# A change to a kernel

A Trainium2 kernel in raw Bass. Each change is traced through the code before it is run; then its result is given, and at the end why.

## The kernel

This version passes the check below. Parts that the changes do not touch are left out, as marked.

~~~python
from contextlib import ExitStack
import concourse.bass as bass
from concourse import mybir
F32 = mybir.dt.float32
BF16 = mybir.dt.bfloat16
ALU = mybir.AluOpType
ACT = mybir.ActivationFunctionType
AX_X = mybir.AxisListType.X
NG = 32
NB = 2
S = 128
D = 256
T = NB * S
EPS = 1e-5
LT = 3
LA = 2
BIG = 3.0e38
NPROJ = 1288
class Engine:
    def __init__(self, sem):
        self.sem, self.n, self.q, self.met = sem, 0, [], {}
    def wait(self, tokens):
        for sem, value in tokens:
            if self.met.get(id(sem), 0) < value:
                self.met[id(sem)] = value
                self.q.append(lambda e, s=sem, v=value: e.wait_ge(s, v))
    def op(self, fn, *tokens, last=True):
        self.wait(tokens)
        if not last:
            self.q.append(fn)
            return None
        self.n += 1
        self.q.append(lambda e: fn(e).then_inc(self.sem, 1))
        return (self.sem, self.n)
    def run(self, e):
        for f in self.q:
            f(e)
class Banks:
    def __init__(self, tiles):
        self.idle = [(t, None) for t in tiles]
    def take(self):
        tile, token = self.idle.pop(0)
        return tile, ([token] if token else [])
    def give(self, tile, token):
        self.idle.append((tile, token))
class Slots:
    def __init__(self, tiles):
        self.tiles, self.free = tiles, [[] for _ in tiles]
    def __getitem__(self, i):
        return self.tiles[i % len(self.tiles)]
    def readers(self, i):
        return self.free[i % len(self.tiles)]
    def read_by(self, i, tokens):
        self.free[i % len(self.tiles)] = list(tokens)
def merge(streams, weights):
    done = [0] * len(streams)
    live = [s is not None for s in streams]
    while any(live):
        i = min((k for k in range(len(streams)) if live[k]), key=lambda k: (done[k] + 0.5) / weights[k])
        try:
            next(streams[i])
            done[i] += 1
        except StopIteration:
            live[i] = False
    return done
def program(nc, a):
    with ExitStack() as ctx:
        def sb(name, shape, dt=F32):
            return ctx.enter_context(nc.sbuf_tensor(name, shape, dt))
        def sem(name):
            return ctx.enter_context(nc.semaphore(name))
        def slots(name, n, shape, dt=F32):
            return Slots([sb(f"{name}{i}", shape, dt) for i in range(n)])
        PE, DV, AC, GP, SP = (Engine(sem(f"s_{n}")) for n in ("pe", "dve", "act", "pool", "sp"))
        banks = Banks([ctx.enter_context(nc.psum_tensor(f"bank{i}", [128, 512], F32)) for i in range(8)])
        dma_sems = {}
        def dma(name, out, in_, *tokens):
            if name not in dma_sems:
                dma_sems[name] = [sem("d_" + name), 0]
            rec = dma_sems[name]
            SP.wait(tokens)
            if rec[1]:
                SP.wait([(rec[0], rec[1])])
            rec[1] += 16
            SP.q.append(lambda e, s=rec[0]: e.dma_start(out, in_).then_inc(s, 16))
            return (rec[0], rec[1])
        ident = sb("ident", [128, 128])
# ... lines 88 to 91 left out
        wq = sb("wq", [128, 2, 256])
        wk = sb("wk", [128, 2, 256])
        wv = sb("wv", [128, 2, 512])
        wk1 = sb("wk1", [128, 2, 256])
        wq1 = sb("wq1", [128, 2, 256])
        wo = sb("wo", [128, 2, 256])
        win = sb("win", [128, 2, NPROJ])
        wout = sb("wout", [128, 4, 256])
        pc = sb("pc", [128, 20])
# ... lines 101 to 103 left out
        h8 = sb("h8", [128, 3, 8])
# ... lines 105 to 112 left out
        vbias = sb("vbias", [128, 512], BF16)
        mhalf = sb("mhalf", [128, 1])
        kb = sb("kb", [128, 2, 2])
        bq1 = sb("bq1", [128, 2])
# ... lines 117 to 119 left out
        QT = slots("QT", 2, [128, 2, T])
        KT = slots("KT", 2, [128, 2, NB, 2, 128])
        V0 = slots("V0", 2, [128, NB, 16, 17])
        K1T = slots("K1T", 6, [128, 2, T])
        V1 = slots("V1", 6, [128, NB, 8, 33])
        PA = slots("PA", LT + 1, [128, 4, 128])
        PTA = slots("PTA", LA + 1, [128, 4, 128])
        PC_ = slots("PC", LT + 1, [128, 4, 128])
        PTC = slots("PTC", LA + 1, [128, 4, 128])
        X2 = slots("X2", 5, [128, NB, D])
        sta = slots("sta", 4, [128, 48])
        stb = slots("stb", 4, [128, 16])
        stn = slots("stn", 4, [128, 1])
        stc = slots("stc", 4, [128, 32])
        xa = slots("xa", 2, [128, 256])
        xn = slots("xn", 2, [128, 256])
        xnT = slots("xnT", 2, [128, 2, T])
        XP = slots("XP", 3, [128, NB, 131])
        ACC = slots("ACC", 4, [128, NB, 128])
        XC = slots("XC", 2, [128, 6, T])
        SZ = slots("SZ", 2, [128, 512])
        dts = sb("dts", [128, 8, 8 * NB])
        dtt = slots("dtt", 3, [128, 8 * NB])
        decT = slots("decT", 2, [8 * NB, 128])
        DB = slots("DB", 2, [128, 1024])
        L = slots("L", 2, [128, 8, 128])
        XH = slots("XH", 1, [128, 512])
        DX = slots("DX", 2, [128, 512])
        Y = slots("Y", 2, [128, 512])
        UT = slots("UT", 2, [128, 4, 128])
        xh = slots("xh", 2, [128, 256])
        HT = slots("HT", 2, [128, 2, T])
        Q1T = slots("Q1T", 2, [128, 2, T])
        oc = slots("oc", 2, [128, 256])
        OT = slots("OT", 1, [128, 2, 128])
        res = slots("res", 2, [128, 256])
        junk = sb("junk", [128, 512], BF16)
        scratch = nc.dram_tensor("dec_scratch", [NG, NB * 8 * 128], F32, kind="Internal").ap()
        s0, s1, s2 = UT[0][:, 0:2, :], UT[0][:, 2, :].bitcast(BF16), Y[0][:, 0:256]
        s0 = s0.rearrange("p a b -> p (a b)")
        def bcast(v, n):
            return v.rearrange("(a n) -> a n", a=1).to_broadcast([128, n])
# ... lines 162 to 164 left out
        t_pc = dma("c_pc", pc[:, :], a["pcols"])
# ... lines 166 to 170 left out
        def load(name, ring, g):
            if g < NG:
                loads[name, g] = dma(f"{name}{g % len(ring.tiles)}", ring[g][:, :, :], a[name][g], *ring.readers(g))
# ... lines 174 to 176 left out
        t_h8 = dma("c_h8", h8[:, :, :], a["heads"].rearrange("a (b c) -> a b c", b=3).to_broadcast([128, 3, 8]))
        t_bv = dma("c_bv", bvr[:, :], bcast(a["bv"], 256))
        t_mr = dma("c_mr", mrow[:, :], a["pad"].to_broadcast([128, 128]))
        t_gam = dma("c_gam", gam[:, :], bcast(a["gamma"], 256))
        t_bet = dma("c_bet", bet[:, :], bcast(a["beta"], 256))
# ... lines 182 to 184 left out
        t_wo = dma("w_wo", wo[:, :, :], a["wo"])
        t_ones = GP.op(lambda e: e.memset(onesb[:, :], 1.0))
        t_mh = GP.op(lambda e: e.memset(mhalf[:, :], -0.5))
        t_pad = []
        for i in range(3):
            t_pad.append(GP.op(lambda e, i=i: e.memset(XP[i][:, :, 0:3], 0.0)))
        for i in range(2):
            t_pad.append(GP.op(lambda e, i=i: e.memset(decT[i][:, 0:1], 0.0)))
            t_pad.append(GP.op(lambda e, i=i: e.memset(V0[i][:, :, :, 16:17], 1.0)))
        for i in range(6):
            t_pad.append(GP.op(lambda e, i=i: e.memset(V1[i][:, :, :, 32:33], 1.0)))
        t_id8 = [GP.op(lambda e, h=h: e.tensor_copy(id8[:, h, :], ident[:, :]), consts) for h in range(8)][-1]
        t_sq = DV.op(lambda e: e.tensor_scalar(sq[:, :], mi[:, :], 0.0, 0.25, ALU.not_equal, ALU.mult), t_mi)
        t_kb = DV.op(lambda e: e.tensor_scalar(kb[:, 0, :], pc[:, 2:4], par[:, 0:1], None, ALU.mult), t_pc, t_par)
# ... lines 199 to 203 left out
        def split3(src, n, dst, token):
            t = DV.op(lambda e: e.tensor_copy(s1[:, 0:n], src), token, t_sel)
            p = DV.op(lambda e: e.tensor_scalar(s0[:, 0:n], s1[:, 0:n], sel[:, 0:1], None, ALU.mult), t)
            r = DV.op(lambda e: e.tensor_tensor(s2[:, 0:n], src, s1[:, 0:n], ALU.subtract), t)
            for i in (1, 2):
                t = DV.op(lambda e: e.tensor_copy(s1[:, 0:n], s2[:, 0:n]), r, p)
                p = DV.op(lambda e, i=i: e.scalar_tensor_tensor(out=s0[:, 0:n], in0=s1[:, 0:n], scalar=sel[:, i:i + 1],
                                                                in1=s0[:, 0:n], op0=ALU.mult, op1=ALU.add), t, p)
                r = DV.op(lambda e: e.tensor_tensor(s2[:, 0:n], s2[:, 0:n], s1[:, 0:n], ALU.subtract), t)
            return DV.op(lambda e: e.tensor_copy(dst, s0[:, 0:n]), p, r)
# ... lines 214 to 227 left out
        bk, w = banks.take()
# ... lines 229 to 240 left out
        tok = {}
        def project(w_ap, src, m, *tokens):
            bk, free = banks.take()
            for k in range(2):
                t = PE.op(lambda e, k=k: e.matmul(bk[:, 0:T], w_ap[:, k, m * 128:(m + 1) * 128], src[:, k, :],
                                                  start=(k == 0), stop=(k == 1)), *tokens, *free, last=(k == 1))
            return bk, t
        def turns(bk, src, col, n, *tokens, last=True):
            for i in range(n):
                t = PE.op(lambda e, i=i: e.transpose(bk[:, col + i * 128:col + (i + 1) * 128], src(i), ident[:, :]),
                          *tokens, consts, last=(last and i == n - 1))
            return t
        def softmax_part(bk, t_s, ring, n, st, scale, tokens, mcol):
            P = ring[n]
            v = bk[:, :].rearrange("p (i k) -> p i k", i=4)
            mx = st[:, mcol:mcol + 4]
            t_m = DV.op(lambda e: e.tensor_reduce(mx, v, AX_X, ALU.max), t_s, *tokens)
            t_d = DV.op(lambda e: e.tensor_tensor(P[:, :, :], v, mx.unsqueeze(2).to_broadcast([128, 4, 128]),
                                                  ALU.subtract), t_m, *ring.readers(n))
            banks.give(bk, t_d)
            return lambda: AC.op(lambda e: e.activation(P[:, :, :], P[:, :, :], ACT.Exp, scale=scale), t_d)
        def layer_stats(src, st, c, token, *more):
            t = DV.op(lambda e: e.bn_stats(st[:, c + 2:c + 8], src), token, *more)
            t = DV.op(lambda e: e.bn_aggr(st[:, c:c + 2], st[:, c + 2:c + 8]), t)
            t = GP.op(lambda e: e.tensor_scalar(st[:, c + 1:c + 2], st[:, c + 1:c + 2], EPS, None, ALU.add), t)
            return GP.op(lambda e: e.tensor_tensor(st[:, c + 1:c + 2], st[:, c + 1:c + 2], mhalf[:, :], ALU.pow), t, t_mh)
        qa = [0]
        def stream_a1(g):
# ... lines 269 to 296 left out
            for b in range(NB):
# ... lines 298 to 304 left out
                AC.op(lambda e, bk=bk, b=b: e.activation(
                    V0[g][:, b, :, 0:16], bk[:, 0:256].rearrange("p (h d) -> p h d", h=16), ACT.Relu),
                    t, *t_pad, *V0.readers(g))
                t_v.append(AC.op(lambda e, bk=bk, b=b: e.activation(
                    V1[g][:, b, :, 0:32], bk[:, 256:512].rearrange("p (h d) -> p h d", h=8), ACT.Copy),
                    t, *V1.readers(g)))
                banks.give(bk, t_v[-1])
                yield
# ... lines 313 to 316 left out
        def stream_a2(g):
# ... lines 318 to 322 left out
            N = len(units)
            t_last = None
            for i in range(N + LT + LA):
# ... lines 326 to 338 left out
                if LT <= i < N + LT:
# ... lines 340 to 342 left out
                    P = PA[n]
# ... lines 344 to 352 left out
                if LT + LA <= i:
# ... lines 354 to 358 left out
                    for q in range(4):
                        hd = (q // 2) * 8 + 2 * j + q % 2
                        t = PE.op(lambda e, o=o, n=n, q=q, b=b, hd=hd: e.matmul(
                            o[:, hd * 17:hd * 17 + 17], PTA[n][:, q, :], V0[g][:, b, hd, :], start=True, stop=True),
                            pt_t[i - LT - LA], t_v[b], *free, last=(q == 3))
                    PTA.read_by(n, [t])
                    t_last = t
                    if j == 3:
                        yield
                        ns = g * NB + b
                        st = sta[ns]
                        ov = o[:, 0:272].rearrange("p (h d) -> p h d", h=16)
                        xv = xa[ns][:, :].rearrange("p (h d) -> p h d", h=16)
                        t = DV.op(lambda e, st=st, ov=ov: e.reciprocal(st[:, 16:32].unsqueeze(2), ov[:, :, 16:17]), t)
                        t = DV.op(lambda e, st=st, ov=ov, xv=xv: e.tensor_tensor(
# ... lines 374 to 396 left out
            qa[0] += N
        def stream_b1(g):
            t_r = []
            for b in range(NB):
# ... lines 401 to 519 left out
        def fetch(ns):
            g, b = ns // NB, ns % NB
            t_db[ns] = dma(f"db{ns % 2}", DB[ns][:, :], scratch[g, b * 1024:(b + 1) * 1024].rearrange(
                "(a n) -> a n", a=1).to_broadcast([128, 1024]), tok["scr", g], *DB.readers(ns))
        hv = lambda x: x.rearrange("p (h d) -> p h d", h=8)
        def first_half(ns):
# ... lines 526 to 534 left out
            t_dx = GP.op(lambda e: e.tensor_tensor(
                hv(DX[ns][:, :]), hv(XH[ns][:, :]),
                h8[:, 2, :].unsqueeze(2).to_broadcast([128, 8, 64]), ALU.mult), t, *DX.readers(ns))
            t_xd = GP.op(lambda e: e.tensor_tensor(
                hv(XH[ns][:, :]), hv(XH[ns][:, :]),
                dtt[g][:, b * 8:b * 8 + 8].unsqueeze(2).to_broadcast([128, 8, 64]), ALU.mult), t_dx, t_dt)
            t_l = DV.op(lambda e: e.tensor_tensor_scan(
# ... lines 542 to 554 left out
            if b == NB - 1:
                XC.read_by(g, [t_gm])
            yield
            bz, free = banks.take()
            for k in range(2):
                t_x = PE.op(lambda e, k=k: e.matmul(bz[:, :], xnT[g][:, k, ts], win[:, k, 0:512],
                                                    start=(k == 0), stop=(k == 1)), tok["xnT", g], *free,
                            last=(k == 1))
# ... lines 563 to 573 left out
            for h in range(8):
                t = PE.op(lambda e, h=h: e.matmul(
                    by[:, h * 64:h * 64 + 64], L[ns][:, h, :], XH[ns][:, h * 64:h * 64 + 64],
                    start=True, stop=True), t_m, t_xd, *free, last=(h == 7))
            L.read_by(ns, [t])
            XH.read_by(ns, [t])
# ... lines 580 to 590 left out
        def second_half(ns):
            g, b = ns // NB, ns % NB
            st = stb[ns]
            t_y = tok["y", ns]
            t = t_sqr = AC.op(lambda e: e.activation(junk[:, :], Y[ns][:, :], ACT.Square, accum_out=st[:, 1:2]),
                              t_y, (AC.sem, AC.n), *stb.readers(ns))
            t = GP.op(lambda e: e.tensor_scalar(st[:, 1:2], st[:, 1:2], 1.0 / 512, EPS, ALU.mult, ALU.add), t)
            t_r2 = GP.op(lambda e: e.tensor_tensor(st[:, 1:2], st[:, 1:2], mhalf[:, :], ALU.pow), t)
            bu, free = banks.take()
            t = turns(bu, lambda i: Y[ns][:, i * 128:(i + 1) * 128], 0, 4, t_y, *free)
            Y.read_by(ns, [t, t_sqr])
            t = AC.op(lambda e: e.activation(UT[ns][:, :, :], bu[:, :].rearrange(
                "p (k t) -> p k t", k=4), ACT.Copy), t, *UT.readers(ns))
            banks.give(bu, t)
            yield
            yield
            bo, free = banks.take()
            t_u = t
            for k in range(4):
                t = PE.op(lambda e, k=k: e.matmul(bo[:, 0:256], UT[ns][:, k, :], wout[:, k, :],
                                                  start=(k == 0), stop=(k == 3)), t_u, t_wo2, *free, last=(k == 3))
            UT.read_by(ns, [t])
            hh = X2[g][:, b, :]
            t = DV.op(lambda e: e.scalar_tensor_tensor(
                out=hh, in0=bo[:, 0:256], scalar=st[:, 1:2], in1=X2[g][:, b, :], op0=ALU.mult, op1=ALU.add),
                t, t_r2)
            banks.give(bo, t)
            t = layer_stats(hh, st, 2, t)
            yield
# ... lines 620 to 630 left out
            tok["h", g] = t
        def stream_b2(g):
            for b in range(NB):
                ns = g * NB + b
# ... lines 635 to 644 left out
        qc = [0]
        def stream_c(g):
# ... lines 647 to 654 left out
            units = [(p, j) for p in range(NB // 2) for j in range(4)]
            exp_t, pt_t, av = {}, {}, {}
            N = len(units)
            for i in range(N + LT + LA):
                if i < N:
                    p, j = units[i]
                    n = qc[0] + i
                    ns = g * (NB // 2) + p
                    bk, free = banks.take()
                    r3 = slice(32 * j, 32 * j + 3)
                    r = slice(32 * j, 32 * j + 32)
                    for q in range(4):
                        b, m = 2 * p + q // 2, q % 2
                        tt = slice(b * 128, (b + 1) * 128)
                        t_s = PE.op(lambda e, bk=bk, q=q, m=m, tt=tt, r=r: e.matmul(
                            bk[:, q * 128:(q + 1) * 128], Q1T[g][r, m, tt], K1T[g][r, m, tt],
                            start=(q == 0), stop=False), t_q, t_k1, *free, last=False)
                    t_s = PE.op(lambda e, bk=bk, r3=r3: e.matmul(bk[:, :], onesb[r3, :], maskb[r3, :, :].rearrange(
                        "p a k -> p (a k)"), start=False, stop=True), t_mb, t_ones)
                    late_exp = softmax_part(bk, t_s, PC_, n, stc[ns], 32 ** -0.5,
                                            stc.readers(ns) if j == 0 else [], 4 * j)
                    yield
                if LT <= i < N + LT:
                    n = qc[0] + i - LT
                    bk, free = banks.take()
                    P = PC_[n]
                    t = turns(bk, lambda q, P=P: P[:, q, :], 0, 4, exp_t[i - LT], *free)
                    PC_.read_by(n, [t])
                    t = AC.op(lambda e, bk=bk, n=n: e.activation(PTC[n][:, :, :], bk[:, :].rearrange(
                        "p (i k) -> p i k", i=4), ACT.Copy), t, *PTC.readers(n))
                    banks.give(bk, t)
                    pt_t[i - LT] = t
                    yield
                if i < N:
                    exp_t[i] = late_exp()
                if LT + LA <= i:
                    p, j = units[i - LT - LA]
                    n = qc[0] + i - LT - LA
                    if j == 0:
                        av = {b: banks.take() for b in (2 * p, 2 * p + 1)}
                    for q in range(4):
                        b, m = 2 * p + q // 2, q % 2
                        hd = 4 * m + j
                        o, free = av[b]
                        t = PE.op(lambda e, o=o, n=n, q=q, b=b, hd=hd: e.matmul(
                            o[:, hd * 33:hd * 33 + 33], PTC[n][:, q, :], V1[g][:, b, hd, :], start=True, stop=True),
                            pt_t[i - LT - LA], t_v[b], *free, last=(q == 3))
                    PTC.read_by(n, [t])
                    t_last = t
                    yield
                    if j == 3:
                        for b in (2 * p, 2 * p + 1):
                            ns = g * NB + b
                            o, _ = av[b]
                            st = stc[g * (NB // 2) + p]
                            rc = st[:, 16:24] if b % 2 == 0 else st[:, 24:32]
                            ov = o[:, 0:264].rearrange("p (h d) -> p h d", h=8)
                            xv = oc[ns][:, :].rearrange("p (h d) -> p h d", h=8)
                            t = DV.op(lambda e, rc=rc, ov=ov: e.reciprocal(rc.unsqueeze(2), ov[:, :, 32:33]),
                                      t_last)
                            t = DV.op(lambda e, rc=rc, ov=ov, xv=xv: e.tensor_tensor(
                                xv, ov[:, :, 0:32], rc.unsqueeze(2).to_broadcast([128, 8, 32]), ALU.mult),
                                t, *oc.readers(ns))
                            stc.read_by(g * (NB // 2) + p, [t])
                            banks.give(o, t)
                            yield
                            bt, free = banks.take()
                            t = turns(bt, lambda i, ns=ns: oc[ns][:, i * 128:(i + 1) * 128], 0, 2, t, *free)
                            oc.read_by(ns, [t])
                            t = AC.op(lambda e, bt=bt, ns=ns: e.activation(OT[ns][:, :, :], bt[:, 0:256].rearrange(
                                "p (k t) -> p k t", k=2), ACT.Copy), t, *OT.readers(ns))
                            banks.give(bt, t)
                            yield
                            bo, free = banks.take()
                            t_ot = t
                            for k in range(2):
                                t = PE.op(lambda e, bo=bo, ns=ns, k=k: e.matmul(
                                    bo[:, 0:256], OT[ns][:, k, :], wo[:, k, :], start=(k == 0), stop=(k == 1)),
                                    t_ot, t_wo, *free, last=(k == 1))
                            OT.read_by(ns, [t])
                            yield
                            t = DV.op(lambda e, bo=bo, ns=ns, b=b: e.tensor_tensor(
                                res[ns][:, :], bo[:, 0:256], X2[g][:, b, :], ALU.add), t, *res.readers(ns))
                            t_h = t
                            banks.give(bo, t)
                            t = dma(f"out{ns % 2}", a["out"][g, :, b, :], res[ns][:, :], t)
                            res.read_by(ns, [t])
                            yield
            K1T.read_by(g, [t_s])
            Q1T.read_by(g, [t_s])
            V1.read_by(g, [t_last])
            X2.read_by(g, [t_h])
            qc[0] += N
        lags = ((stream_a1, 0, 8, NG), (stream_a2, 1, 30, NG), (stream_b1, 2, 30, NG), (stream_b2, 3, 30, NG + 1),
                (stream_c, 5, 22, NG))
        for step in range(NG + 5):
            merge([f(step - lag) if 0 <= step - lag < n else None for f, lag, _, n in lags],
                  [w for _, _, w, _ in lags])
        SP.wait([(rec[0], rec[1]) for rec in dma_sems.values()])
# ... lines 754 to 759 left out
def kernel(x, ctx_1024, mask_BxS2_ik0, mask_1xS2_bf0, **w):
# ... lines 761 to 765 left out
    def feature_major(v):
        return np.ascontiguousarray(v.reshape(NG, T, 2, 128).transpose(0, 3, 2, 1))
    def rows(v):
        return np.ascontiguousarray(v.reshape(-1, 128, v.shape[-1]).transpose(1, 0, 2))
    def cols(v):
        return v.reshape(-1, 128).T
    p = np.arange(128)
    pcols = np.zeros((128, 20), np.float32)
    for at, n, name in ((0, 2, "L0_xattn_bq"), (2, 2, "L0_xattn_bk"), (4, 2, "L1_xattn_m_norm_w"),
                        (6, 4, "L1_xattn_gnorm_w"), (10, 2, "L1_xattn_ca_ln_w"), (12, 2, "L1_xattn_ca_ln_b")):
        pcols[:, at:at + n] = cols(w[name])
    arrays = {
        "ident": np.eye(128, dtype=np.float32),
        "par": np.stack([(p // 16 + 1) % 2, (p // 16) % 2], 1).astype(np.float32),
        "sel": np.stack([p % 32 == i for i in range(3)], 1).astype(np.float32),
# ... lines 781 to 783 left out
        "heads": np.concatenate([w["L1_xattn_dt_bias"], w["L1_xattn_A_log"], w["L1_xattn_D_skip"]])[None],
        "maskT": np.ascontiguousarray(np.asarray(mask_BxS2_ik0).T),
        "pad": np.asarray(mask_1xS2_bf0),
        "xT": feature_major(x), "cT": feature_major(c),
        "xt": np.ascontiguousarray(x.reshape(NG, NB, S, D).transpose(0, 2, 1, 3)),
        "wq": rows(w["L0_xattn_Wq"]), "wk": rows(w["L0_xattn_Wk"]),
        "wv": rows(np.concatenate([w["L0_xattn_Wv"], w["L1_xattn_Wv"]], 1)),
        "wk1": rows(w["L1_xattn_Wk"]), "wq1": rows(w["L1_xattn_Wq"]), "wo": rows(w["L1_xattn_Wo"]),
        "win": rows(w["L1_xattn_in_proj_w"]), "wout": rows(w["L1_xattn_out_proj_w"]),
        "bv": w["L0_xattn_bv"], "gamma": w["L0_xattn_gamma"], "beta": w["L0_xattn_beta"],
    }
    nc = bacc.Bacc("TRN2", target_bir_lowering=False, num_devices=1)
    args, ins = {}, {}
    for name, v in arrays.items():
        ins["in_" + name] = v
        args[name] = nc.dram_tensor("in_" + name, v.shape, mybir.dt.from_np(v.dtype), kind="ExternalInput").ap()
    args["out"] = nc.dram_tensor("out_x", (NG, S, NB, D), F32, kind="ExternalOutput").ap()
# ... lines 801 to 805 left out
~~~

## The check

Each version is built for the chip and then run in the instruction-level simulator with its race detector on. The run must end, and the outputs must be finite and agree with the reference within bounds. A version can fail by a data race, a semaphore race, a deadlock, NaN or inf, wrong values, a read of memory that it has not written, or a refusal by the build. The simulator fills memory that was never written with NaN and refuses most reads of bytes that still belong to an earlier tile. The race detector takes semaphore waits and drains, with what follows from them, as order. Queue order serves between TensorE's matmuls and transposes, except in the row-tile case below; on another engine it does not order a compute instruction's write after an earlier compute instruction's read, whatever the distance. It also counts as data races, when nothing orders them, two engines on one PSUM bank and 32-partition quadrant, reads included; two matmuls from different row tiles of one tiling mode into one bank and quadrant; and two Pool instructions in which different Q7 cores both read or both write the same 16 partitions, the cores being counted from each operand's start partition. A wait on an engine's compute instruction covers its earlier compute instructions. Most reads of SBUF or PSUM bytes last written under another tensor's name are refused, padding included.

## Change 1, to the kernel above

~~~diff
--- before.py
+++ after.py
@@ -13,9 +13,12 @@
 T = NB * S
 EPS = 1e-5
 LT = 3
+LTC = 4
 LA = 2
 BIG = 3.0e38
 NPROJ = 1288
+SHARE = (8, 34, 30, 32, 22)
+PHASE = (0.5, 0.5, 0.5, 0.5, 0.5)
 class Engine:
     def __init__(self, sem):
         self.sem, self.n, self.q, self.met = sem, 0, [], {}
@@ -52,11 +55,11 @@
         return self.free[i % len(self.tiles)]
     def read_by(self, i, tokens):
         self.free[i % len(self.tiles)] = list(tokens)
-def merge(streams, weights):
+def merge(streams, weights, phases):
     done = [0] * len(streams)
     live = [s is not None for s in streams]
     while any(live):
-        i = min((k for k in range(len(streams)) if live[k]), key=lambda k: (done[k] + 0.5) / weights[k])
+        i = min((k for k in range(len(streams)) if live[k]), key=lambda k: (done[k] + phases[k]) / weights[k])
         try:
             next(streams[i])
             done[i] += 1
@@ -101,7 +104,7 @@
         cw = sb("cw", [128, 6, 5])
         gam = sb("gam", [128, 256])
         bet = sb("bet", [128, 256])
-        h8 = sb("h8", [128, 3, 8])
+        h8 = sb("h8", [128, 2, 8])
         negA = sb("negA", [128, 8])
         mrow = sb("mrow", [128, 128], mybir.dt.uint8)
         mi = sb("mi", [128, 64], mybir.dt.int32)
@@ -112,20 +115,22 @@
         bvr = sb("bvr", [128, 256])
         vbias = sb("vbias", [128, 512], BF16)
         mhalf = sb("mhalf", [128, 1])
+        ones1 = sb("ones1", [128, 1])
         kb = sb("kb", [128, 2, 2])
         bq1 = sb("bq1", [128, 2])
         xT = slots("xT", 1, [128, 2, T])
         cT = slots("cT", 1, [128, 2, T])
         xt = slots("xt", 2, [128, NB, D])
+        OA = slots("OA", 1, [128, 512])
         QT = slots("QT", 2, [128, 2, T])
         KT = slots("KT", 2, [128, 2, NB, 2, 128])
-        V0 = slots("V0", 2, [128, NB, 16, 17])
+        V0 = slots("V0", 2, [128, NB, 16, 32])
         K1T = slots("K1T", 6, [128, 2, T])
-        V1 = slots("V1", 6, [128, NB, 8, 33])
+        V1 = slots("V1", 6, [128, NB, 8, 32])
         PA = slots("PA", LT + 1, [128, 4, 128])
         PTA = slots("PTA", LA + 1, [128, 4, 128])
-        PC_ = slots("PC", LT + 1, [128, 4, 128])
-        PTC = slots("PTC", LA + 1, [128, 4, 128])
+        PC_ = slots("PC", LTC + 1, [128, 4, 128])
+        PTC = slots("PTC", LA + 2, [128, 4, 128])
         X2 = slots("X2", 5, [128, NB, D])
         sta = slots("sta", 4, [128, 48])
         stb = slots("stb", 4, [128, 16])
@@ -135,27 +140,26 @@
         xn = slots("xn", 2, [128, 256])
         xnT = slots("xnT", 2, [128, 2, T])
         XP = slots("XP", 3, [128, NB, 131])
-        ACC = slots("ACC", 4, [128, NB, 128])
+        ACC = slots("ACC", 3, [128, NB, 128])
         XC = slots("XC", 2, [128, 6, T])
         SZ = slots("SZ", 2, [128, 512])
         dts = sb("dts", [128, 8, 8 * NB])
         dtt = slots("dtt", 3, [128, 8 * NB])
         decT = slots("decT", 2, [8 * NB, 128])
         DB = slots("DB", 2, [128, 1024])
-        L = slots("L", 2, [128, 8, 128])
+        L = slots("L", 1, [128, 8, 128])
         XH = slots("XH", 1, [128, 512])
         DX = slots("DX", 2, [128, 512])
         Y = slots("Y", 2, [128, 512])
-        UT = slots("UT", 2, [128, 4, 128])
+        SQ = slots("SQ", 1, [128, 4, 128])
         xh = slots("xh", 2, [128, 256])
         HT = slots("HT", 2, [128, 2, T])
         Q1T = slots("Q1T", 2, [128, 2, T])
-        oc = slots("oc", 2, [128, 256])
-        OT = slots("OT", 1, [128, 2, 128])
-        res = slots("res", 2, [128, 256])
-        junk = sb("junk", [128, 512], BF16)
+        OT = slots("OT", 1, [128, 4, 128])
+        res = slots("res", 1, [128, NB, 256])
+        junk = sb("junk", [128, 256], BF16)
         scratch = nc.dram_tensor("dec_scratch", [NG, NB * 8 * 128], F32, kind="Internal").ap()
-        s0, s1, s2 = UT[0][:, 0:2, :], UT[0][:, 2, :].bitcast(BF16), Y[0][:, 0:256]
+        s0, s1, s2 = SQ[0][:, 0:2, :], SQ[0][:, 2, :].bitcast(BF16), Y[0][:, 0:256]
         s0 = s0.rearrange("p a b -> p (a b)")
         def bcast(v, n):
             return v.rearrange("(a n) -> a n", a=1).to_broadcast([128, n])
@@ -174,7 +178,7 @@
         load("xT", xT, 0)
         load("cT", cT, 0)
         load("xt", xt, 0)
-        t_h8 = dma("c_h8", h8[:, :, :], a["heads"].rearrange("a (b c) -> a b c", b=3).to_broadcast([128, 3, 8]))
+        t_h8 = dma("c_h8", h8[:, :, :], a["heads"].rearrange("a (b c) -> a b c", b=2).to_broadcast([128, 2, 8]))
         t_bv = dma("c_bv", bvr[:, :], bcast(a["bv"], 256))
         t_mr = dma("c_mr", mrow[:, :], a["pad"].to_broadcast([128, 128]))
         t_gam = dma("c_gam", gam[:, :], bcast(a["gamma"], 256))
@@ -185,14 +189,14 @@
         t_wo = dma("w_wo", wo[:, :, :], a["wo"])
         t_ones = GP.op(lambda e: e.memset(onesb[:, :], 1.0))
         t_mh = GP.op(lambda e: e.memset(mhalf[:, :], -0.5))
+        t_one = GP.op(lambda e: e.memset(ones1[:, :], 1.0))
         t_pad = []
         for i in range(3):
             t_pad.append(GP.op(lambda e, i=i: e.memset(XP[i][:, :, 0:3], 0.0)))
         for i in range(2):
             t_pad.append(GP.op(lambda e, i=i: e.memset(decT[i][:, 0:1], 0.0)))
-            t_pad.append(GP.op(lambda e, i=i: e.memset(V0[i][:, :, :, 16:17], 1.0)))
-        for i in range(6):
-            t_pad.append(GP.op(lambda e, i=i: e.memset(V1[i][:, :, :, 32:33], 1.0)))
+            t = GP.op(lambda e, i=i: e.memset(V0[i][:, :, :, 16:32], 0.0))
+            t_pad.append(GP.op(lambda e, i=i: e.memset(V0[i][:, :, :, 16:17], 1.0), t))
         t_id8 = [GP.op(lambda e, h=h: e.tensor_copy(id8[:, h, :], ident[:, :]), consts) for h in range(8)][-1]
         t_sq = DV.op(lambda e: e.tensor_scalar(sq[:, :], mi[:, :], 0.0, 0.25, ALU.not_equal, ALU.mult), t_mi)
         t_kb = DV.op(lambda e: e.tensor_scalar(kb[:, 0, :], pc[:, 2:4], par[:, 0:1], None, ALU.mult), t_pc, t_par)
@@ -306,7 +310,7 @@
                     V0[g][:, b, :, 0:16], bk[:, 0:256].rearrange("p (h d) -> p h d", h=16), ACT.Relu),
                     t, *t_pad, *V0.readers(g))
                 t_v.append(AC.op(lambda e, bk=bk, b=b: e.activation(
-                    V1[g][:, b, :, 0:32], bk[:, 256:512].rearrange("p (h d) -> p h d", h=8), ACT.Copy),
+                    V1[g][:, b, :, :], bk[:, 256:512].rearrange("p (h d) -> p h d", h=8), ACT.Copy),
                     t, *V1.readers(g)))
                 banks.give(bk, t_v[-1])
                 yield
@@ -357,17 +361,24 @@
                         av[b] = banks.take()
                     o, free = av[b]
                     for q in range(4):
-                        hd = (q // 2) * 8 + 2 * j + q % 2
-                        t = PE.op(lambda e, o=o, n=n, q=q, b=b, hd=hd: e.matmul(
-                            o[:, hd * 17:hd * 17 + 17], PTA[n][:, q, :], V0[g][:, b, hd, :], start=True, stop=True),
+                        t = PE.op(lambda e, o=o, n=n, q=q, b=b, j=j: e.matmul(
+                            o[32 * q:32 * q + 32, j * 128:(j + 1) * 128], V0[g][:, b, 4 * j + q, :],
+                            PTA[n][:, q, :], start=True, stop=True),
                             pt_t[i - LT - LA], t_v[b], *free, last=(q == 3))
                     PTA.read_by(n, [t])
                     t_last = t
                     if j == 3:
                         yield
                         ns = g * NB + b
+                        t = AC.op(lambda e, o=o, ns=ns: e.activation(OA[ns][:, :], o[:, :], ACT.Copy), t, *OA.readers(ns))
+                        banks.give(o, t)
+                        yield
+                        o, free = banks.take()
+                        t = turns(o, lambda i, ns=ns: OA[ns][:, i * 128:(i + 1) * 128], 0, 4, t, *free)
+                        OA.read_by(ns, [t])
+                        yield
                         st = sta[ns]
-                        ov = o[:, 0:272].rearrange("p (h d) -> p h d", h=16)
+                        ov = o[:, :].rearrange("p (h d) -> p h d", h=16)
                         xv = xa[ns][:, :].rearrange("p (h d) -> p h d", h=16)
                         t = DV.op(lambda e, st=st, ov=ov: e.reciprocal(st[:, 16:32].unsqueeze(2), ov[:, :, 16:17]), t)
                         t = DV.op(lambda e, st=st, ov=ov, xv=xv: e.tensor_tensor(
@@ -521,6 +532,7 @@
             g, b = ns // NB, ns % NB
             t_db[ns] = dma(f"db{ns % 2}", DB[ns][:, :], scratch[g, b * 1024:(b + 1) * 1024].rearrange(
                 "(a n) -> a n", a=1).to_broadcast([128, 1024]), tok["scr", g], *DB.readers(ns))
+        cv = lambda x: x.rearrange("p (c t) -> p c t", c=4)
         hv = lambda x: x.rearrange("p (h d) -> p h d", h=8)
         def first_half(ns):
             g, b = ns // NB, ns % NB
@@ -533,11 +545,11 @@
             t = AC.op(lambda e: e.activation(XH[ns][:, :], bx[:, :], ACT.Copy), t_x, *XH.readers(ns))
             banks.give(bx, t)
             t_dx = GP.op(lambda e: e.tensor_tensor(
-                hv(DX[ns][:, :]), hv(XH[ns][:, :]),
-                h8[:, 2, :].unsqueeze(2).to_broadcast([128, 8, 64]), ALU.mult), t, *DX.readers(ns))
+                cv(DX[ns][:, :]), XC[g][:, 0:4, ts],
+                pc[:, 14:18].unsqueeze(2).to_broadcast([128, 4, 128]), ALU.mult), t_xc, t_pc, *DX.readers(ns))
             t_xd = GP.op(lambda e: e.tensor_tensor(
                 hv(XH[ns][:, :]), hv(XH[ns][:, :]),
-                dtt[g][:, b * 8:b * 8 + 8].unsqueeze(2).to_broadcast([128, 8, 64]), ALU.mult), t_dx, t_dt)
+                dtt[g][:, b * 8:b * 8 + 8].unsqueeze(2).to_broadcast([128, 8, 64]), ALU.mult), t, t_dt)
             t_l = DV.op(lambda e: e.tensor_tensor_scan(
                 L[ns][:, :, :].rearrange("p h t -> p (h t)"), DB[ns][:, :],
                 id8[:, :, :].rearrange("p h t -> p (h t)"), 0.0, ALU.mult, ALU.add),
@@ -553,13 +565,14 @@
                 t_l, t_gm)
             banks.give(bg, t_m)
             if b == NB - 1:
-                XC.read_by(g, [t_gm])
+                XC.read_by(g, [t_gm, t_dx])
             yield
             bz, free = banks.take()
-            for k in range(2):
-                t_x = PE.op(lambda e, k=k: e.matmul(bz[:, :], xnT[g][:, k, ts], win[:, k, 0:512],
-                                                    start=(k == 0), stop=(k == 1)), tok["xnT", g], *free,
-                            last=(k == 1))
+            for c in range(4):
+                for k in range(2):
+                    t_x = PE.op(lambda e, c=c, k=k: e.matmul(
+                        bz[:, c * 128:(c + 1) * 128], win[:, k, c * 128:(c + 1) * 128], xnT[g][:, k, ts],
+                        start=(k == 0), stop=(k == 1)), tok["xnT", g], *free, last=(c == 3 and k == 1))
             if b == NB - 1:
                 xnT.read_by(g, [t_x])
             t = AC.op(lambda e: e.activation(SZ[ns][:, :], bz[:, :], ACT.Tanh), t_x, *SZ.readers(ns))
@@ -573,7 +586,8 @@
             by, free = banks.take()
             for h in range(8):
                 t = PE.op(lambda e, h=h: e.matmul(
-                    by[:, h * 64:h * 64 + 64], L[ns][:, h, :], XH[ns][:, h * 64:h * 64 + 64],
+                    by[64 * (h % 2):64 * (h % 2) + 64, (h // 2) * 128:(h // 2 + 1) * 128],
+                    XH[ns][:, h * 64:h * 64 + 64], L[ns][:, h, :],
                     start=True, stop=True), t_m, t_xd, *free, last=(h == 7))
             L.read_by(ns, [t])
             XH.read_by(ns, [t])
@@ -592,28 +606,27 @@
             g, b = ns // NB, ns % NB
             st = stb[ns]
             t_y = tok["y", ns]
-            t = t_sqr = AC.op(lambda e: e.activation(junk[:, :], Y[ns][:, :], ACT.Square, accum_out=st[:, 1:2]),
-                              t_y, (AC.sem, AC.n), *stb.readers(ns))
-            t = GP.op(lambda e: e.tensor_scalar(st[:, 1:2], st[:, 1:2], 1.0 / 512, EPS, ALU.mult, ALU.add), t)
-            t_r2 = GP.op(lambda e: e.tensor_tensor(st[:, 1:2], st[:, 1:2], mhalf[:, :], ALU.pow), t)
-            bu, free = banks.take()
-            t = turns(bu, lambda i: Y[ns][:, i * 128:(i + 1) * 128], 0, 4, t_y, *free)
-            Y.read_by(ns, [t, t_sqr])
-            t = AC.op(lambda e: e.activation(UT[ns][:, :, :], bu[:, :].rearrange(
-                "p (k t) -> p k t", k=4), ACT.Copy), t, *UT.readers(ns))
-            banks.give(bu, t)
-            yield
+            t_sq2 = AC.op(lambda e: e.activation(SQ[ns][:, :, :], cv(Y[ns][:, :]), ACT.Square), t_y, *SQ.readers(ns))
+            yield
+            t = GP.op(lambda e: e.tensor_tensor(SQ[ns][:, 0:2, :], SQ[ns][:, 0:2, :], SQ[ns][:, 2:4, :], ALU.add), t_sq2)
+            t_s2 = GP.op(lambda e: e.tensor_tensor(SQ[ns][:, 0, :], SQ[ns][:, 0, :], SQ[ns][:, 1, :], ALU.add), t)
             yield
             bo, free = banks.take()
-            t_u = t
             for k in range(4):
-                t = PE.op(lambda e, k=k: e.matmul(bo[:, 0:256], UT[ns][:, k, :], wout[:, k, :],
-                                                  start=(k == 0), stop=(k == 3)), t_u, t_wo2, *free, last=(k == 3))
-            UT.read_by(ns, [t])
+                PE.op(lambda e, k=k: e.matmul(bo[:, 0:256], Y[ns][:, k * 128:(k + 1) * 128], wout[:, k, :],
+                                              start=(k == 0), stop=(k == 3)), t_y, t_wo2, *free, last=False)
+            t_o = PE.op(lambda e: e.matmul(bo[:, 256:257], SQ[ns][:, 0, :], ones1[:, :], start=True, stop=True),
+                        t_s2, t_one)
+            SQ.read_by(ns, [t_o])
+            Y.read_by(ns, [t_o])
+            t = DV.op(lambda e: e.tensor_scalar(st[:, 1:2], bo[:, 256:257], 1.0 / 512, EPS, ALU.mult, ALU.add),
+                      t_o, *stb.readers(ns))
+            t_r2 = GP.op(lambda e: e.tensor_tensor(st[:, 1:2], st[:, 1:2], mhalf[:, :], ALU.pow), t, t_mh)
+            yield
             hh = X2[g][:, b, :]
             t = DV.op(lambda e: e.scalar_tensor_tensor(
                 out=hh, in0=bo[:, 0:256], scalar=st[:, 1:2], in1=X2[g][:, b, :], op0=ALU.mult, op1=ALU.add),
-                t, t_r2)
+                t_o, t_r2)
             banks.give(bo, t)
             t = layer_stats(hh, st, 2, t)
             yield
@@ -652,104 +665,93 @@
                 banks.give(bk, t_q)
                 yield
             HT.read_by(g, [t])
-            units = [(p, j) for p in range(NB // 2) for j in range(4)]
-            exp_t, pt_t, av = {}, {}, {}
-            N = len(units)
-            for i in range(N + LT + LA):
+            exp_t, pt_t = {}, {}
+            N = 4
+            st = stc[g]
+            for i in range(N + LTC + LA):
                 if i < N:
-                    p, j = units[i]
                     n = qc[0] + i
-                    ns = g * (NB // 2) + p
                     bk, free = banks.take()
-                    r3 = slice(32 * j, 32 * j + 3)
-                    r = slice(32 * j, 32 * j + 32)
+                    r3 = slice(32 * i, 32 * i + 3)
+                    r = slice(32 * i, 32 * i + 32)
                     for q in range(4):
-                        b, m = 2 * p + q // 2, q % 2
-                        tt = slice(b * 128, (b + 1) * 128)
+                        m, tt = q % 2, slice((q // 2) * 128, (q // 2 + 1) * 128)
                         t_s = PE.op(lambda e, bk=bk, q=q, m=m, tt=tt, r=r: e.matmul(
                             bk[:, q * 128:(q + 1) * 128], Q1T[g][r, m, tt], K1T[g][r, m, tt],
                             start=(q == 0), stop=False), t_q, t_k1, *free, last=False)
                     t_s = PE.op(lambda e, bk=bk, r3=r3: e.matmul(bk[:, :], onesb[r3, :], maskb[r3, :, :].rearrange(
                         "p a k -> p (a k)"), start=False, stop=True), t_mb, t_ones)
-                    late_exp = softmax_part(bk, t_s, PC_, n, stc[ns], 32 ** -0.5,
-                                            stc.readers(ns) if j == 0 else [], 4 * j)
-                    yield
-                if LT <= i < N + LT:
-                    n = qc[0] + i - LT
+                    softmax_part(bk, t_s, PC_, n, st, 1.0, stc.readers(g) if i == 0 else [], 4 * i)
+                    t_d = (DV.sem, DV.n)
+                    yield
+                if 1 <= i <= N:
+                    n = qc[0] + i - 1
+                    rc = st[:, 16 + 4 * (i - 1):20 + 4 * (i - 1)]
+                    t = DV.op(lambda e, rc=rc: e.reciprocal(rc, rc), exp_t[i - 1])
+                    exp_t[i - 1] = GP.op(lambda e, n=n, rc=rc: e.tensor_tensor(
+                        PC_[n][:, :, :], PC_[n][:, :, :], rc.unsqueeze(2).to_broadcast([128, 4, 128]), ALU.mult), t)
+                    if i == N:
+                        stc.read_by(g, [exp_t[i - 1]])
+                    yield
+                if LTC <= i < N + LTC:
+                    n = qc[0] + i - LTC
                     bk, free = banks.take()
                     P = PC_[n]
-                    t = turns(bk, lambda q, P=P: P[:, q, :], 0, 4, exp_t[i - LT], *free)
+                    t = turns(bk, lambda q, P=P: P[:, q, :], 0, 4, exp_t[i - LTC], *free)
                     PC_.read_by(n, [t])
                     t = AC.op(lambda e, bk=bk, n=n: e.activation(PTC[n][:, :, :], bk[:, :].rearrange(
                         "p (i k) -> p i k", i=4), ACT.Copy), t, *PTC.readers(n))
                     banks.give(bk, t)
-                    pt_t[i - LT] = t
+                    pt_t[i - LTC] = t
                     yield
                 if i < N:
-                    exp_t[i] = late_exp()
-                if LT + LA <= i:
-                    p, j = units[i - LT - LA]
-                    n = qc[0] + i - LT - LA
-                    if j == 0:
-                        av = {b: banks.take() for b in (2 * p, 2 * p + 1)}
                     for q in range(4):
-                        b, m = 2 * p + q // 2, q % 2
-                        hd = 4 * m + j
-                        o, free = av[b]
-                        t = PE.op(lambda e, o=o, n=n, q=q, b=b, hd=hd: e.matmul(
-                            o[:, hd * 33:hd * 33 + 33], PTC[n][:, q, :], V1[g][:, b, hd, :], start=True, stop=True),
-                            pt_t[i - LT - LA], t_v[b], *free, last=(q == 3))
-                    PTC.read_by(n, [t])
-                    t_last = t
-                    yield
-                    if j == 3:
-                        for b in (2 * p, 2 * p + 1):
-                            ns = g * NB + b
-                            o, _ = av[b]
-                            st = stc[g * (NB // 2) + p]
-                            rc = st[:, 16:24] if b % 2 == 0 else st[:, 24:32]
-                            ov = o[:, 0:264].rearrange("p (h d) -> p h d", h=8)
-                            xv = oc[ns][:, :].rearrange("p (h d) -> p h d", h=8)
-                            t = DV.op(lambda e, rc=rc, ov=ov: e.reciprocal(rc.unsqueeze(2), ov[:, :, 32:33]),
-                                      t_last)
-                            t = DV.op(lambda e, rc=rc, ov=ov, xv=xv: e.tensor_tensor(
-                                xv, ov[:, :, 0:32], rc.unsqueeze(2).to_broadcast([128, 8, 32]), ALU.mult),
-                                t, *oc.readers(ns))
-                            stc.read_by(g * (NB // 2) + p, [t])
-                            banks.give(o, t)
-                            yield
-                            bt, free = banks.take()
-                            t = turns(bt, lambda i, ns=ns: oc[ns][:, i * 128:(i + 1) * 128], 0, 2, t, *free)
-                            oc.read_by(ns, [t])
-                            t = AC.op(lambda e, bt=bt, ns=ns: e.activation(OT[ns][:, :, :], bt[:, 0:256].rearrange(
-                                "p (k t) -> p k t", k=2), ACT.Copy), t, *OT.readers(ns))
-                            banks.give(bt, t)
-                            yield
-                            bo, free = banks.take()
-                            t_ot = t
-                            for k in range(2):
-                                t = PE.op(lambda e, bo=bo, ns=ns, k=k: e.matmul(
-                                    bo[:, 0:256], OT[ns][:, k, :], wo[:, k, :], start=(k == 0), stop=(k == 1)),
-                                    t_ot, t_wo, *free, last=(k == 1))
-                            OT.read_by(ns, [t])
-                            yield
-                            t = DV.op(lambda e, bo=bo, ns=ns, b=b: e.tensor_tensor(
-                                res[ns][:, :], bo[:, 0:256], X2[g][:, b, :], ALU.add), t, *res.readers(ns))
-                            t_h = t
-                            banks.give(bo, t)
-                            t = dma(f"out{ns % 2}", a["out"][g, :, b, :], res[ns][:, :], t)
-                            res.read_by(ns, [t])
-                            yield
+                        exp_t[i] = AC.op(lambda e, n=n, q=q, i=i: e.activation(
+                            PC_[n][:, q, :], PC_[n][:, q, :], ACT.Exp, scale=32 ** -0.5,
+                            accum_out=st[:, 16 + 4 * i + q:17 + 4 * i + q]), t_d)
+                if i >= LTC + LA and (i - LTC - LA) % 2 == 1:
+                    k = (i - LTC - LA) // 2
+                    if k == 0:
+                        o, free = banks.take()
+                    for b in range(NB):
+                        for m in range(2):
+                            for j in (2 * k, 2 * k + 1):
+                                c = 2 * m + j % 2
+                                t_o = PE.op(lambda e, o=o, b=b, k=k, c=c, n=qc[0] + j, m=m: e.matmul(
+                                    o[32 * c:32 * c + 32, (2 * b + k) * 128:(2 * b + k + 1) * 128],
+                                    V1[g][:, b, 4 * k + c, :], PTC[n][:, 2 * b + m, :], start=True, stop=True),
+                                    pt_t[j], t_v[b], *free, last=(b == 1 and c == 3))
+                    for j in (2 * k, 2 * k + 1):
+                        PTC.read_by(qc[0] + j, [t_o])
+                    yield
+            t_ot = AC.op(lambda e, o=o: e.activation(OT[g][:, :, :], o[:, :].rearrange("p (k t) -> p k t", k=4),
+                                                     ACT.Copy), t_o, *OT.readers(g))
+            banks.give(o, t_ot)
+            yield
+            yield
+            bo, free = banks.take()
+            for b in range(NB):
+                for k in range(2):
+                    t = PE.op(lambda e, bo=bo, b=b, k=k: e.matmul(
+                        bo[:, b * 256:(b + 1) * 256], OT[g][:, 2 * b + k, :], wo[:, k, :],
+                        start=(k == 0), stop=(k == 1)), t_ot, t_wo, *free, last=(b == 1 and k == 1))
+            OT.read_by(g, [t])
+            yield
+            t_h = DV.op(lambda e, bo=bo: e.tensor_tensor(
+                res[g][:, :, :], bo[:, :].rearrange("p (b c) -> p b c", b=NB), X2[g][:, :, :], ALU.add),
+                t, *res.readers(g))
+            banks.give(bo, t_h)
+            t = dma(f"out{g % len(res.tiles)}", a["out"][g], res[g][:, :, :], t_h)
+            res.read_by(g, [t])
+            yield
             K1T.read_by(g, [t_s])
             Q1T.read_by(g, [t_s])
-            V1.read_by(g, [t_last])
+            V1.read_by(g, [t_o])
             X2.read_by(g, [t_h])
             qc[0] += N
-        lags = ((stream_a1, 0, 8, NG), (stream_a2, 1, 30, NG), (stream_b1, 2, 30, NG), (stream_b2, 3, 30, NG + 1),
-                (stream_c, 5, 22, NG))
+        lags = ((stream_a1, 0, NG), (stream_a2, 1, NG), (stream_b1, 2, NG), (stream_b2, 3, NG + 1), (stream_c, 5, NG))
         for step in range(NG + 5):
-            merge([f(step - lag) if 0 <= step - lag < n else None for f, lag, _, n in lags],
-                  [w for _, _, w, _ in lags])
+            merge([f(step - lag) if 0 <= step - lag < n else None for f, lag, n in lags], SHARE, PHASE)
         SP.wait([(rec[0], rec[1]) for rec in dma_sems.values()])
         block = ctx.enter_context(nc.Block())
         block.tensor(PE.run)
@@ -771,9 +773,15 @@
         return v.reshape(-1, 128).T
     p = np.arange(128)
     pcols = np.zeros((128, 20), np.float32)
-    for at, n, name in ((0, 2, "L0_xattn_bq"), (2, 2, "L0_xattn_bk"), (4, 2, "L1_xattn_m_norm_w"),
+    for at, n, name in ((4, 2, "L1_xattn_m_norm_w"),
                         (6, 4, "L1_xattn_gnorm_w"), (10, 2, "L1_xattn_ca_ln_w"), (12, 2, "L1_xattn_ca_ln_b")):
         pcols[:, at:at + n] = cols(w[name])
+    pcols[:, 14:18] = cols(np.repeat(w["L1_xattn_D_skip"], 64))
+    order = np.concatenate([16 * (4 * j + 2 * m + e) + np.arange(16)
+                            for m in range(2) for j in range(4) for e in range(2)])
+    pcols[:, 0:2], pcols[:, 2:4] = cols(w["L0_xattn_bq"][order]), cols(w["L0_xattn_bk"][order])
+    order1 = np.concatenate([32 * (4 * k + 2 * m + i) + np.arange(32)
+                             for m in range(2) for k in range(2) for i in range(2)])
     arrays = {
         "ident": np.eye(128, dtype=np.float32),
         "par": np.stack([(p // 16 + 1) % 2, (p // 16) % 2], 1).astype(np.float32),
@@ -781,14 +789,14 @@
         "pcols": pcols,
         "convp": np.ascontiguousarray(np.concatenate(
             [w["L1_xattn_conv_w"].reshape(6, 128, 4), w["L1_xattn_conv_b"].reshape(6, 128, 1)], 2).transpose(1, 0, 2)),
-        "heads": np.concatenate([w["L1_xattn_dt_bias"], w["L1_xattn_A_log"], w["L1_xattn_D_skip"]])[None],
+        "heads": np.concatenate([w["L1_xattn_dt_bias"], w["L1_xattn_A_log"]])[None],
         "maskT": np.ascontiguousarray(np.asarray(mask_BxS2_ik0).T),
         "pad": np.asarray(mask_1xS2_bf0),
         "xT": feature_major(x), "cT": feature_major(c),
         "xt": np.ascontiguousarray(x.reshape(NG, NB, S, D).transpose(0, 2, 1, 3)),
-        "wq": rows(w["L0_xattn_Wq"]), "wk": rows(w["L0_xattn_Wk"]),
+        "wq": rows(w["L0_xattn_Wq"][:, order]), "wk": rows(w["L0_xattn_Wk"][:, order]),
         "wv": rows(np.concatenate([w["L0_xattn_Wv"], w["L1_xattn_Wv"]], 1)),
-        "wk1": rows(w["L1_xattn_Wk"]), "wq1": rows(w["L1_xattn_Wq"]), "wo": rows(w["L1_xattn_Wo"]),
+        "wk1": rows(w["L1_xattn_Wk"][:, order1]), "wq1": rows(w["L1_xattn_Wq"][:, order1]), "wo": rows(w["L1_xattn_Wo"]),
         "win": rows(w["L1_xattn_in_proj_w"]), "wout": rows(w["L1_xattn_out_proj_w"]),
         "bv": w["L0_xattn_bv"], "gamma": w["L0_xattn_gamma"], "beta": w["L0_xattn_beta"],
     }
~~~

### Trace

1. Hunks in order.
   - Constants `LTC`, `SHARE`, `PHASE`; `merge` takes phases.
   - `h8` loses its third row; `ones1` and `OA` are new.
   - V0 is padded to 32 columns, V1 cut to 32. PC goes to 5 slots, PTC to 4.
   - ACC drops to 3 slots and L to 1. UT becomes SQ (1 slot, also holding the setup scratch s0/s1). oc is gone, OT doubles, res is one slot of two blocks, junk is halved.
   - Memsets change for V0; the V1 ones are dropped.
   - stream_a2: AV is transposed into column tiles, copied to OA, and turned back.
   - first_half: DX comes from XC, bz and by are feature-major, L has one slot.
   - second_half: squares go to SQ, and a ones matmul writes `bo[:, 256:257]`.
   - stream_c: normalises before AV, AV is transposed, one output per g.
   - Host: column permutations `order`, `order1`, and D in pcols 14:18.

2. V0 padding. Columns 16:32 are zeroed, then 16:17 set to 1 after waiting on `t`. Only the second token is in `t_pad`, and it covers the first. The AC write of 0:16 waits on `*t_pad`, and the AV matmul waits on `t_v[b]`, a later AC token. All 32 stationary columns are therefore defined and ordered. V1 has no extra column, and its AC copy writes all 32.

3. a2 AV. For b, j, q: stationary `V0[g][:, b, 4*j+q, :]` is [128,32], moving `PTA[n][:, q, :]` is [128,128], output is partitions 32q..32q+31, columns j*128. Starts are 0/32/64/96, which the Trainium skill gives as the column-tile positions. K=128, so no row tiles differ. Does start=True on every matmul damage a neighbour? It clears bits, not data, and nothing accumulates here.
   - After j=3 all 4×4 blocks are full. AC copies to OA after token `t`, then gives the bank.
   - Turn i gives [token, 32q+d] at columns i*128, so head 4i+q sits at 32(4i+q). `h=16` gives d=32 with the denominator at 16, matching `ov[:, :, 16:17]`.
   - OA has one slot, and `OA.readers(ns)` is the PE turn of the previous ns.

4. Head order for layer 0. `order` puts head 4j+2m+e at position m*128+32j+16e. The old formula read that position as q=2m+e, since `hd = (q // 2) * 8 + 2 * j + q % 2`. The new head is 4j+q, so they agree. Biases bq and bk are permuted alike, and `par` still splits by 16. V and the output stay in natural order.

5. Late binding, since lambdas run after the whole trace. a2 binds o, n, q, b, j, ns. The c matmul binds o, b, k, c, n, m. The exp binds n, q, i, with `st` assigned once per stream_c call. In second_half, `bo` and `st` are assigned once and k is bound. In first_half, c and k are bound. Nothing is left loose.

6. first_half. `by` row 64(h%2)+d, column chunk h//2 is feature 64h+d, and XH^T·L gives the transposed old product. bz chunk c is win^T·xn, the same layout. DX multiplies XC chunks 0..3 by D repeated 64 times. All are [128,512] in one layout, so flat combining stays consistent.
   - `t_xc` is defined in left-out lines, as are the elementwise lines that end in Y.
   - XH: `t_xd` now waits on the AC copy `t` directly, and DX no longer touches XH. Losing the wait on `t_dx` costs nothing: `t_dx` still precedes `t_xd` on Pool, so a wait on the latter covers it.
   - XC is now read by Pool too, and `XC.read_by(g, [t_gm, t_dx])` includes it.

7. L with one slot. Is its reader registered before the next scan is traced? `XH.read_by` stands beside `L.read_by`, and XH already has one slot and is written earlier in first_half than L. The trace order that serves XH serves L. The L wait itself is in a left-out line. ACC's uses are wholly left out; its ring works by the same mechanism, but 3 slots cannot be proved here.

8. second_half. AC squares Y into SQ after t_y and SQ.readers. Pool folds chunks 2,3 into 0,1, then 1 into 0, each waiting on the previous token. PE accumulates bo[:,0:256] over four k, then writes column 256 with start=True: this clears bank bits after the first group has ended, so its data remain. The result is [token,1], the sum over 512 features.
   - DV takes it from PSUM with `t_o` and stb.readers; Pool applies pow to SBUF only; DV finishes hh after t_r2. The bank is given at that DV token.
   - `Y.read_by(ns, [t_o])` omits AC's square, but t_o waits on t_s2, which waits on t_sq2. This closes.
   - `ones1` is awaited through t_one.
   - SQ[0] held split3 scratch; its first AC write waits only on t_y. Y's data come from a long chain through DV, whose later tokens cover the setup ops, and Y[0] itself was the s2 scratch.

9. stream_c timing. N=4, LTC=4, LA=2, so i runs 0..9.
   - i=0: scores, max, subtract; `t_d = (DV.sem, DV.n)` is the subtract, since softmax_part emits nothing on DV after it. Four exps write sums to columns 16..19.
   - i=1: DV takes the reciprocal after the exps, Pool scales P, and exp_t[0] becomes the Pool token.
   - i=4: exp_t[3] is replaced, then unit 0 is turned after its Pool token.
   - i=7: pt_t[3] exists before k=0 runs with j=0,1. i=9: k=1 with j=2,3. The last token falls at b=1, m=1, odd j, where c=3.
   - PTC's four slots are exactly one g; both read_by calls precede the next g. PC's five slots cover four units.
   - stc is reused after four g. The last Pool token waits on the last reciprocal, which waits on the exps and so on t_d. All earlier users are covered.

10. Layer 1 order. `order1` position m*128+32(2k+i) holds head 4k+2m+i. For j=2k+i the AV uses c=2m+j%2 and V1 head 4k+c, which is equal. Output row 32c+d in chunk 2b+k is feature k*128+32c+d, matching `wo[:, k, :]`. P index 2b+m matches q. res [128,2,256] equals `a["out"][g]`, and its rewrite waits on the DMA.

11. Banks. Stream c formerly held two AV banks plus another; now it holds o, or bo after o is given. b2 gains one held over a yield. Peak demand does not rise, so `pop(0)` is not newly starved. All tokens exist when used, so no wait cycle can form.

12. Space. Growth: OA 2048, V0 3840, PC 2048, PTC 2048, SQ 2048, OT 1024, ones1 4 = 13060. Cuts: V1 384, ACC 1024, L 4096, UT 4096, oc 2048, junk 512, h8 32 = 12192. Net +868 bytes. Visible tensors sum to roughly 206 KB, and with id8, the masks and small ones to about 212.5 KB against about 212,800 bytes. Several shapes are left out, so the total cannot be formed; it is tight, and the cuts keep the growth small.

13. Weighing. No printed line shows an unordered access, an unwritten read or a wrong index. Residual risks are the space total, ACC at three slots, and any left-out use of pc columns 14:18. The riskiest new accesses are the transposed AVs, reading padded V0 in stream_a2 and PTC in stream_c, closed by the `t_pad` and `pt_t[j]` waits. The forecast is a pass.

Verdict before the run: it passes the check (chance of passing: 76 in 100).

### Result

The version failed with a data race.

~~~text
RaceCondition: Single-core race (core 0)
READ(PC0) without proper synchronization with prior op WRITE(PC0) which is Pool instruction #131, but this READ is only synchronized with Pool instructions through #129.
Prior Instruction I-20686 :  PL TensorTensor wait:S[s_dve]>=318 out=[dt.float32@PC0_set:[[512, 128], [1, 512]]] in=[dt.float32@PC0_set:[[512, 128], [1, 512]], dt.float32@stc0_set+16:[[32, 128], [1, 4], [0, 128]]] op=AluOpType.mult  update:S[s_pool]++1
Current Instruction I-16359 : ACT Activation out=[dt.float32@PC0_set:[[512, 128], [1, 128]], dt.float32@stc0_set+20:[[32, 128], [1, 1]]] in=[dt.float32@PC0_set:[[512, 128], [1, 128]], 0, 0.1767766952966369, 0] func=ActivationFunctionType.Exp  update:S[s_act]++1
~~~

## Trying a fix

The message sets an ACT Exp on PC0, with its sum going to `stc0_set+20`, against Pool #131, the multiply of PC0 by `stc0_set+16`; the Exp is ordered only after Pool #129. Column 20 is 16 + 4*1 + 0, so the Exp has i=1, q=0 and belongs on PC1. At i=1 the new block `if 1 <= i <= N` runs first and sets `n = qc[0] + i - 1`, which is 0. The later `lambda e, n=n, q=q, i=i` then binds that n. Binding early does not help when the name has already been reassigned. Units 1 to 3 thus exponentiate the previous unit's slot. The repair must give the Exp its own unit's slot; waiting on Pool #131 would leave wrong values. Binding `n=qc[0] + i` there is independent of every reassignment above it.

~~~diff
--- before.py
+++ after.py
@@ -707,5 +707,5 @@
                 if i < N:
                     for q in range(4):
-                        exp_t[i] = AC.op(lambda e, n=n, q=q, i=i: e.activation(
+                        exp_t[i] = AC.op(lambda e, n=qc[0] + i, q=q, i=i: e.activation(
                             PC_[n][:, q, :], PC_[n][:, q, :], ACT.Exp, scale=32 ** -0.5,
                             accum_out=st[:, 16 + 4 * i + q:17 + 4 * i + q]), t_d)
~~~

Each Exp now takes the slot that its own subtract wrote, and `t_d` names that subtract. Pool's multiply for unit i-1 touches another slot, and the reciprocal waits on the Exps whose sums it reads. Each PC slot is rewritten only after its turn, through `PC_.readers(n)`. The patch adds no instruction, tile or wait. What remains is a second fault hidden behind this one, likely only in left-out lines such as the ACC ring, so a pass is expected. Chance of passing: 88 in 100.

The patched version passed the check.

The run confirms the cause and the patch: with `n=qc[0] + i` each Exp works on its own unit's slot and the check passes, though the patched version was not run on a chip. It cures the fault, adds no wait and gives up nothing of the change. The same patched line serves units 1 to 3. No other printed line captures the reassigned `n` where another unit is meant.

## Why change 1 failed

The rule is the detector's: semaphore waits, with what follows from them, count as order between engines. The Exp waits only on `t_d`, the Vector subtract, so nothing orders it after Pool's multiply of the slot that it wrongly names.

The earlier kernel was protected because `softmax_part(..., n, ...)` fixed `P = ring[n]` before its returned lambda was used.

A chip would be harmed (not run): the engines are unsynchronized, per the Trainium skill. At g=0, in any order, PC0 is exponentiated twice and PC3 receives no exp; PC1's exp, moved to trip 2, is unordered with its own scaling.

The trace in hindsight. Step 5's "The exp binds n, q, i" is true but fell short: it checked that `n` was captured, not which value it held. Step 9 ran i=1 only as far as the Pool token that replaces `exp_t[0]` and never reached the second `if i < N:`, the exp's, in that trip, although 1 < 4.

Writing n beside each line at g=0, i=1 would have shown it: 1 after the scores, 0 after the middle block, and still 0 at the exp. Trip 0 is clean because the middle block is skipped, so the one trip that step 9 traced through the exp hid the fault.

Step 9's "PC's five slots cover four units" counts slots and says nothing of which slot the exp reads. Step 13's statement that no printed line shows an unordered access or a wrong index is false on both counts. The space and ACC doubts of steps 7 and 12 did not stop the patched version, which passed.

To carry over. When a change inserts a block into a software-pipelined loop body that reassigns a shared index, write that index's value at every later use in the same trip, for a trip in which both the inserted block and that use run. A default argument such as `n=n` freezes whatever value stands there, right or wrong.
